# A change to a kernel

A Trainium2 kernel in raw Bass. Each change is traced through the code before it is run; then its result is given, and at the end why.

## The inputs

The reference program's inputs, by name, type and shape:

~~~text
L0_attn_x: float32 [1, 2048, 128]
L0_attn_Wq: float32 [128, 128]
L0_attn_bq: float32 [128]
L0_attn_Wk: float32 [128, 128]
L0_attn_bk: float32 [128]
L0_attn_Wv: float32 [128, 128]
L0_attn_bv: float32 [128]
L0_attn_Wo: float32 [128, 128]
L0_attn_bo: float32 [128]
L0_attn_decay_params: float32 [16, 2]
L0_attn_mix_weights: float32 [16, 2]
L0_ffn_g1: float32 [128]
L0_ffn_g2: float32 [128]
L0_ffn_Wq: float32 [128, 128]
L0_ffn_Wkc: float32 [32, 128]
L0_ffn_Wvc: float32 [32, 128]
L0_ffn_Wo: float32 [128, 128]
L0_ffn_Wr: float32 [8, 128]
L0_ffn_expert_bias: float32 [8]
L0_ffn_sW1: float32 [128, 128]
L0_ffn_sW2: float32 [128, 128]
L0_ffn_sW3: float32 [128, 128]
L0_ffn_eW1: float32 [8, 128, 128]
L0_ffn_eW2: float32 [8, 128, 128]
L0_ffn_eW3: float32 [8, 128, 128]
L1_attn_W_in: float32 [128, 128]
L1_attn_W_k: float32 [256, 128]
L1_attn_W_v: float32 [256, 128]
L1_attn_W_q: float32 [256, 128]
L1_attn_W_beta: float32 [256, 128]
L1_attn_b_beta: float32 [8, 32]
L1_attn_W_out: float32 [128, 256]
L1_ffn_rms_w: float32 [128]
L1_ffn_gate_w: float32 [64, 128]
L1_ffn_w13: float32 [64, 128, 128]
L1_ffn_w2: float32 [64, 64, 128]
L1_ffn_sw_gate: float32 [128, 64]
L1_ffn_sw_up: float32 [128, 64]
L1_ffn_sw_down: float32 [64, 128]
~~~

## The kernel

This version passes the check below. Parts that the changes do not touch are left out, as marked.

~~~python
from contextlib import ExitStack
import numpy as np
import concourse.bass as bass
from concourse import mybir
F32 = mybir.dt.float32
BF16 = mybir.dt.bfloat16
ALU = mybir.AluOpType
ACT = mybir.ActivationFunctionType
AX = mybir.AxisListType
P = 128
D = 128
T = 2048
NT = T // P
QT = 512
NQ = T // QT
GW = 2 * QT - P
LEAST = -3.0e38
SPLIT_K = (0, 0, 1, 0, 1, 2)
SPLIT_Q = (0, 1, 0, 2, 1, 0)
class Links:
    def __init__(self, engine, sem):
        self.engine, self.sem, self.n = engine, sem, 0
    def __call__(self, ins):
        ins.then_inc(self.sem, 1)
        self.n += 1
        self.engine.wait_ge(self.sem, self.n)
class Shared:
    pass
class Room:
    def __init__(self, nc, ctx, tag):
        self.nc, self.ctx, self.tag = nc, ctx, tag
        ctx.enter_context(nc.cleanup_on_exit())
    def sb(self, name, shape, dt=F32):
        return self.ctx.enter_context(self.nc.sbuf_tensor(f"{self.tag}_{name}", shape, dt))
    def psum(self):
        return self.ctx.enter_context(self.nc.psum_tensor(f"{self.tag}_ps", [P, 8, QT], F32))
    def sem(self, name):
        return self.nc.alloc_semaphore(name=f"{self.tag}_{name}")
# ... lines 39 to 52 left out
def constants(nc, S, dram):
    with ExitStack() as ctx:
        R = Room(nc, ctx, "c")
# ... lines 56 to 58 left out
        def _(sp):
            for n, dst in (("bv", S.bv), ("bo", S.bo), ("rb", S.rbias)):
                sp.dma_start(dst[:, :], dram[n].partition_broadcast(P)).then_inc(loaded, 16)
            sp.wait_ge(loaded, 48)
# ... lines 63 to 81 left out
def prepare(nc, S, dram):
    with ExitStack() as ctx:
        R = Room(nc, ctx, "p")
# ... lines 85 to 87 left out
        W = R.sb("W", [P, 6, D])
# ... lines 89 to 102 left out
        NA = 32
# ... lines 104 to 119 left out
        def _(act):
# ... lines 121 to 133 left out
            for n in range(NA):
# ... lines 135 to 139 left out
                if par is None:
                    ins = nc.scalar.activation(out, src, ACT.Copy)
                elif n // 4 == 1:
                    ins = nc.scalar.activation(out, src, ACT.Copy, scale=par)
                else:
# ... lines 145 to 147 left out
        def _(pe):
# ... lines 149 to 156 left out
            for n in range(NA):
# ... lines 158 to 160 left out
                if kind < 2:
# ... lines 162 to 166 left out
                    continue
                if kind == 2 and c == 0:
                    pe.wait_ge(wd_ready, 1)
                if kind < 6:
# ... lines 171 to 189 left out
        def _(dve):
# ... lines 191 to 213 left out
                    def dup(c):
                        return pdup[0:1, c, :].rearrange("p (h n d) -> p h n d", n=2, d=8)[:, :, n, :]
# ... lines 216 to 224 left out
            dve.wait_ge(xn_ready, 1)
            normalise(nc, dve, link, S.xn, nx, tmp, st, False, 1e-6, squares, roots, 1).then_inc(nx_ready, 1)
            dve.wait_ge(w_loaded, 16 * 7)
            for c in range(4):
# ... lines 229 to 242 left out
def pieces(nc, S):
    with ExitStack() as ctx:
        R = Room(nc, ctx, "d")
# ... lines 246 to 251 left out
        def ge(h, n):
            return full[:, h % 2, n * GW:(n + 1) * GW]
# ... lines 254 to 261 left out
        def rows(n):
            return 32 if jobs[n][:2] == (2, "k") else P
        @block.gpsimd
        def _(pool):
            nc.gpsimd.iota(up, [[1, T]], base=0, channel_multiplier=0, allow_small_or_imprecise_dtypes=True).then_inc(iotas, 1)
            nc.gpsimd.iota(down, [[-1, T]], base=T - 1, channel_multiplier=0, allow_small_or_imprecise_dtypes=True).then_inc(iotas, 1)
            nc.gpsimd.iota(dist[:, :], [[1, GW]], base=-(QT - P), channel_multiplier=-1, allow_small_or_imprecise_dtypes=True).then_inc(iotas, 1)
            for n in range(len(jobs)):
                r = rows(n)
                pool.wait_ge(high, n + 1)
                if n >= 2:
                    pool.wait_ge(low, n - 1)
                nc.gpsimd.tensor_tensor(rest[0:r, n % 2, :], full[0:r, n % 2, :], cut[0:r, n % 2, 0, :], ALU.subtract).then_inc(rested, 1)
# ... lines 275 to 286 left out
            def cut_middle(n):
                r = rows(n)
                act.wait_ge(rested, n + 1)
                if n >= 2:
                    act.wait_ge(piece_written[1][n % 2], 16 * (n // 2))
                    act.wait_ge(low, n - 1)
                nc.scalar.activation(cut[0:r, n % 2, 1, :], rest[0:r, n % 2, :], ACT.Copy).then_inc(middle, 1)
# ... lines 294 to 304 left out
        def _(dve):
# ... lines 306 to 317 left out
            def finish(n):
                dve.wait_ge(middle, n + 1)
                r = rows(n)
                if n >= 2:
                    dve.wait_ge(piece_written[2][n % 2], 16 * (n // 2))
                nc.vector.tensor_tensor(cut[0:r, n % 2, 2, :], rest[0:r, n % 2, :], cut[0:r, n % 2, 1, :], ALU.subtract).then_inc(low, 1)
            for n, (i, kind, v) in enumerate(jobs):
# ... lines 325 to 330 left out
                if i == 2:
                    r = rows(n)
                    ins = [nc.vector.tensor_scalar(f[0:r], (S.KF if kind == "k" else S.QF)[0:r, :],
                                                   1.0 if kind == "k" else S.scale_f, None, ALU.mult)]
                elif kind == "k":
                    q0, q1 = QT * v, QT * v + QT
                    if v == 0:
# ... lines 338 to 341 left out
                    ins.append(nc.vector.tensor_copy(f[:, q0:q1], S.K2[:, i, q0:q1]))
                    if q1 < T:
                        ins.append(nc.vector.tensor_tensor(f[:, q1:T], S.K2[:, i, q1:T], fw[:, i, 1:T - q1 + 1], ALU.mult))
                elif v == 1:
                    ins = [nc.vector.tensor_scalar(f, S.Q2[:, i, :], S.cols[:, 8:9], None, ALU.mult)]
                else:
                    part = fw[:, i, 0:QT] if v == 0 else rv[:, i, T - QT:T]
                    ins = [nc.vector.scalar_tensor_tensor(f.rearrange("p (a b) -> p a b", b=QT), S.Q2[:, i, :].rearrange("p (a b) -> p a b", b=QT),
                                                          S.cols[:, 6 + i:7 + i], part.unsqueeze(1).to_broadcast([P, NQ, QT]),
                                                          ALU.mult, ALU.mult)]
                ins[-1].then_inc(made, 1)
                if n >= 2:
                    finish(n - 2)
            finish(len(jobs) - 2)
            finish(len(jobs) - 1)
        @block.sync
        def _(sp):
            for h in range(16):
                sp.wait_ge(g_ready, h + 1)
                sp.dma_start(S.GD[h, :, :], g[:, h % 3, :]).then_inc(mask_written[h % 3], 16)
            def store(n, c):
                i, kind, v = jobs[n]
                sp.wait_ge((high, middle, low)[c], n + 1)
                if i == 2:
                    dst = (S.KDF if kind == "k" else S.QDF)[c, :, :]
                else:
                    dst = (S.KD if kind == "k" else S.QD)[v, c, P * i:P * i + P, :]
                sp.dma_start(dst, cut[0:rows(n), n % 2, c, :]).then_inc(piece_written[c][n % 2], 16)
            for n in range(len(jobs)):
                store(n, 0)
                if n >= 1:
                    store(n - 1, 1)
                    store(n - 1, 2)
            store(len(jobs) - 1, 1)
            store(len(jobs) - 1, 2)
            for m in range(3):
                sp.wait_ge(mask_written[m], 16 * len(range(m, 16, 3)))
            for m in range(2):
                for c in range(3):
                    sp.wait_ge(piece_written[c][m], 16 * len(jobs[m::2]))
class Attention:
    LEAD, LAG, PSLOTS, NEAR_LATE = 24, 5, 16, 4
    A_BANKS = (0, 1, 2, 3) * 4
    B_BANKS = (4, 5) * 8
    SUMS_AT, TURN_AT, NORM_AT = 5, 6, 8
    MAX_AT, ROWS_AT, SHIFT_AT, SPREAD_AT, SPREAD_KEEP_AT = 7, 10, 11, 13, 14
    def __init__(self, heads, dv, width, decayed):
        self.heads, self.dv, self.W, self.decayed = heads, dv, width, decayed
        self.rows = [96] if decayed else [96, 96]
        self.near_steps = (1, 4, 8, 11) if decayed else ()
        self.groups = P // width
        self.pairs = heads // 2
    def key_blocks(self, i):
        if not self.decayed:
            return [(kb, False) for kb in range(NT)]
        near = list(range(4 * i, 4 * i + 4))
        far = [kb for kb in range(NT) if kb not in near]
        return [(near.pop(0), True) if s in self.near_steps else (far.pop(0), False) for s in range(NT)]
    def variant(self, i, t):
        return 0 if not self.decayed else (0 if t < i else 1 if t == i else 2)
def attention(nc, S, a):
    W, dv = a.W, a.dv
    NS, NV, NN = len(a.rows), (3 if a.decayed else 1), len(a.near_steps)
    NF = NT - NN
    TILES = 2 * NQ
    BODY = TILES * NT
    with ExitStack() as ctx:
        R = Room(nc, ctx, "t" if a.decayed else "u")
        K = [R.sb(f"K{i}", [P, NS, T], BF16) for i in range(NQ if a.decayed else 1)]
        Q = [R.sb(f"Q{i}", [P, NS, NV, QT], BF16) for i in range(NQ)]
        if a.decayed:
            G, V = R.sb("G", [P, 2, GW]), R.sb("V", [P, 2, NT, W])
            T1, T2 = R.sb("T1", [P, 2, QT]), R.sb("T2", [P, 2, QT])
            junk, mb = R.sb("junk", [P, 2, QT]), R.sb("mb", [P, 2, QT])
        E = R.sb("E", [P, a.PSLOTS, QT])
        mx = R.sb("mx", [P, 2, 4, 4])
        nm, nm16, nm_parts = R.sb("nm", [P, 4]), R.sb("nm16", [P, 4], BF16), R.sb("nm_parts", [P, 2, 4, 2])
        O4 = R.sb("O4", [P, QT])
        rc = R.sb("rc", [P, 4])
        ps = R.psum()
        PV_BANK, MISC = 6, 7
        def since(banks, s):
            return next(d for d in range(1, NT + 1) if banks[(s - d) % NT] == banks[s % NT])
        set_up, started = R.sem("set_up"), R.sem("started")
        tile_loaded = [R.sem(f"tile_loaded{i}") for i in range(NQ)]
        keys_loaded = R.sem("keys_loaded")
        mask_loaded, v_copied = [R.sem(f"mask_loaded{i}") for i in range(2)], R.sem("v_copied")
        a_scored, a_reduced = R.sem("a_scored"), R.sem("a_reduced")
        max_cut, max_ready, row_ready, shift_ready = (R.sem(n) for n in ("max_cut", "max_ready", "row_ready", "shift_ready"))
        spread_ready, spread_kept = R.sem("spread_ready"), R.sem("spread_kept")
        b_scored, near_masked, near_shifted = R.sem("b_scored"), R.sem("near_masked"), R.sem("near_shifted")
        near_exp, far_exp, pv_done = R.sem("near_exp"), R.sem("far_exp"), R.sem("pv_done")
        o_kept, o_turned, o_inverse, o_normed = (R.sem(n) for n in ("o_kept", "o_turned", "o_inverse", "o_normed"))
        block = ctx.enter_context(nc.Block())
        per_load = 16 * (12 if a.decayed else 6)
        def counts(b):
            tile, s = divmod(b, NT)
            near = sum(x < s for x in a.near_steps)
            return tile * NN + near, tile * NF + s - near
        def wait(engine, sem, hp, per_pair, count):
            if not isinstance(hp, int) or hp * per_pair + count > 0:
                engine.wait_ge(sem, hp * per_pair + count)
        def over_pairs(engine, emit):
            emit(0, False)
            if a.pairs > 2:
                with engine.Fori(1, a.pairs - 1) as hp:
                    emit(hp, False)
            emit(a.pairs - 1, True)
        def next_tile(hp, u):
            return (hp, u + 1) if u < TILES - 1 else (hp + 1, 0)
        def last_tile(hp, u):
            return (hp, u - 1) if u else (hp - 1, TILES - 1)
        def any_before(hp, u):
            return u > 0 or not isinstance(hp, int) or hp > 0
        @block.sync
        def _(sp):
            if not a.decayed:
                for r in range(6):
                    st, q = divmod(r, 3)
                    sp.dma_start(K[0][32 * q:32 * q + 32, st, :], S.KDF[SPLIT_K[r], :, :]).then_inc(keys_loaded, 16)
            def load(hp, u):
                i = u % NQ
                h = hp * 2 + u // NQ
                wait(sp, b_scored, hp, BODY, NT * (u - NQ + 1))
                for r in range(6):
                    if a.decayed:
                        sp.dma_start(K[i][16 * r:16 * r + 16, 0, :], S.KD[i, SPLIT_K[r], bass.ds(h * 16, 16), :]).then_inc(tile_loaded[i], 16)
                        sp.dma_start(Q[i][16 * r:16 * r + 16, 0, :, :],
                                     S.QD[:, SPLIT_Q[r], bass.ds(h * 16, 16), QT * i:QT * i + QT].rearrange("v r c -> r v c")).then_inc(tile_loaded[i], 16)
                    else:
                        st, q = divmod(r, 3)
                        sp.dma_start(Q[i][32 * q:32 * q + 32, st, 0, :], S.QDF[SPLIT_Q[r], bass.ds(h * 32, 32), QT * i:QT * i + QT]).then_inc(tile_loaded[i], 16)
            def mask(hp, par):
                if a.decayed:
                    wait(sp, near_masked, hp, TILES * NN, (par - 1) * NQ * NN)
                    sp.dma_start(G[:, par, :], S.GD[bass.ds(hp * 2 + par, 1), :, :].rearrange("a p c -> (a p) c")).then_inc(mask_loaded[par], 16)
            def emit(hp, last):
                if isinstance(hp, int) and hp == 0:
                    mask(0, 0)
                    for u in range(NQ):
                        load(0, u)
                mask(hp, 1)
                for u in range(NQ, TILES):
                    load(hp, u)
                if not last:
                    mask(hp + 1, 0)
                    for u in range(NQ):
                        load(hp + 1, u)
            over_pairs(sp, emit)
        @block.tensor
        def _(pe):
            def score_a(hp, n):
                u, j, t = n // NT, n // 4 % 4, n % 4
                i = u % NQ
                if n % NT == 0:
                    wait(pe, tile_loaded[i], hp, 2 * per_load, per_load * (u // NQ + 1))
                wait(pe, a_reduced, hp, BODY, n - since(a.A_BANKS, n) + 1)
                kk = K[i if a.decayed else 0]
                nc.tensor.matmul(ps[:, a.A_BANKS[n % NT], :], Q[i][0:96, 0, a.variant(i, t), P * j:P * j + P],
                                 kk[0:96, 0, QT * t:QT * t + QT], start=True, stop=True).then_inc(a_scored, 1)
            def rows_of_max(hp, u):
                wait(pe, max_ready, hp, 2 * TILES, 2 * u + 2)
                wait(pe, o_normed, hp, TILES, u - 1)
                for j in range(4):
                    ins = nc.tensor.matmul(ps[0:2, MISC, P * j:P * j + P], nm_parts[:, u % 2, j, :],
                                           S.ident[:, :], start=True, stop=True)
                ins.then_inc(row_ready, 1)
            def spread(hp, u):
                if a.decayed:
                    wait(pe, shift_ready, hp, TILES, u + 1)
                    nc.tensor.matmul(ps[:, MISC, :], S.spread[0:98, :], Q[u % NQ][0:98, 0, 0, :], start=True, stop=True).then_inc(spread_ready, 1)
            def score_b(hp, b):
                u, s = divmod(b, NT)
                i = u % NQ
                kb, _ = a.key_blocks(i)[s]
                ago = b - since(a.B_BANKS, b)
                was_near = ago % NT in a.near_steps
                cn, cf = counts(ago)
                if was_near:
                    wait(pe, near_masked, hp, TILES * NN, cn + 1)
                else:
                    wait(pe, far_exp, hp, TILES * NF, cf + 1)
                if s == 0:
                    wait(pe, shift_ready, hp, TILES, u + 1)
                kk = K[i if a.decayed else 0]
                for st in range(NS):
                    rows = 98 if st == NS - 1 else 96
                    ins = nc.tensor.matmul(ps[:, a.B_BANKS[b % NT], :], kk[0:rows, st, P * kb:P * kb + P],
                                           Q[i][0:rows, st, a.variant(i, kb // 4), :], start=st == 0, stop=st == NS - 1)
                ins.then_inc(b_scored, 1)
            def times_v(hp, b):
                u, s = divmod(b, NT)
                kb, near = a.key_blocks(u % NQ)[s]
                cn, cf = counts(b)
                if near:
                    wait(pe, near_exp, hp, TILES * NN, cn + 1)
                else:
                    wait(pe, far_exp, hp, TILES * NF, cf + 1)
                if s == 0:
                    wait(pe, o_kept, hp, TILES, u)
                    if a.decayed and u % NQ == 0:
                        wait(pe, v_copied, hp, 2, u // NQ + 1)
                g = s % a.groups
                v = V[:, u // NQ, kb, :] if a.decayed else S.Vcp[:, kb, :]
                nc.tensor.matmul(ps[W * g:W * g + W, PV_BANK, :], v, E[:, b % a.PSLOTS, :],
                                 start=s < a.groups, stop=s >= NT - a.groups).then_inc(pv_done, 1)
            def turn(hp, u, last=False):
                wait(pe, o_kept, hp, TILES, u + 1)
                if last:
                    wait(pe, o_normed, hp, TILES, u)
                elif a.decayed:
                    wait(pe, spread_kept, hp, TILES, u + 2)
                for j in range(4):
                    ins = nc.tensor.matmul(ps[:, MISC, W * j:W * j + W], O4[:, P * j:P * j + P],
                                           (S.selo if W == 32 else S.selo2)[:, :], start=True, stop=True)
                ins.then_inc(o_turned, 1)
            def emit(hp, last):
                if isinstance(hp, int) and hp == 0:
                    pe.wait_ge(set_up, 1)
                    if not a.decayed:
                        pe.wait_ge(keys_loaded, 16 * 6)
                    for n in range(NT):
                        score_a(0, n)
                    rows_of_max(0, 0)
                    for n in range(NT, a.LEAD):
                        score_a(0, n)
                    spread(0, 0)
                for b in range(BODY):
                    u, s = divmod(b, NT)
                    n = b + a.LEAD
                    if n < BODY:
                        score_a(hp, n)
                    elif not last:
                        score_a(hp + 1, n - BODY)
                    score_b(hp, b)
                    for done in range(b - a.LAG - 3, b - a.LAG + 1) if s % 4 == 0 else ():
                        if done >= 0:
                            times_v(hp, done)
                        elif any_before(hp, 0):
                            times_v(hp - 1, done + BODY)
                    if s == a.TURN_AT and any_before(hp, u):
                        turn(*last_tile(hp, u))
                    if not (last and u == TILES - 1):
                        if s == a.ROWS_AT:
                            rows_of_max(*next_tile(hp, u))
                        if s == a.SPREAD_AT:
                            spread(*next_tile(hp, u))
                if last:
                    for b in range(BODY - a.LAG - 3, BODY):
                        times_v(hp, b)
                    turn(hp, TILES - 1, True)
            over_pairs(pe, emit)
        @block.vector
        def _(dve):
            def reduce_a(hp, n):
                u, j, t = n // NT, n // 4 % 4, n % 4
                i = u % NQ
                if a.decayed and n % (NQ * NT) == 0:
                    wait(dve, mask_loaded[u // NQ], hp, 16, 16)
                wait(dve, a_scored, hp, BODY, n + 1)
                src, m = ps[:, a.A_BANKS[n % NT], :], mx[:, u % 2, j, t:t + 1]
                if a.decayed and t == i:
                    o = QT - P - P * j
                    wait(dve, a_reduced, hp, BODY, n - 4)
                    dve.nop(nofuse=True)
                    ins = nc.vector.tensor_tensor_reduce(junk[:, j % 2, :], src, G[:, u // NQ, o:o + QT], 1.0, LEAST, ALU.mult, ALU.max, m)
                else:
                    ins = nc.vector.tensor_reduce(m, src, AX.X, ALU.max)
                ins.then_inc(a_reduced, 1)
            def finish_max(hp, u):
                wait(dve, a_reduced, hp, BODY, NT * (u + 1))
                wait(dve, max_ready, hp, 2 * TILES, 2 * u)
                nc.vector.tensor_reduce(nm[:, :], mx[:, u % 2, :, :], AX.X, ALU.max, negate=True).then_inc(max_cut, 1)
                wait(dve, max_cut, hp, 2 * TILES, 2 * u + 1)
                nc.vector.tensor_copy(nm16[:, :], nm[:, :]).then_inc(max_cut, 1)
                wait(dve, max_cut, hp, 2 * TILES, 2 * u + 2)
                wait(dve, row_ready, hp, TILES, u - 1)
                nc.vector.tensor_copy(nm_parts[:, u % 2, :, 0:1], nm16[:, :].unsqueeze(2)).then_inc(max_ready, 1)
                nc.vector.tensor_tensor(nm_parts[:, u % 2, :, 1:2], nm[:, :].unsqueeze(2), nm16[:, :].unsqueeze(2), ALU.subtract).then_inc(max_ready, 1)
            def mask_b(hp, b):
                u, s = divmod(b, NT)
                kb, _ = a.key_blocks(u % NQ)[s]
                cn, _ = counts(b)
                wait(dve, b_scored, hp, BODY, b + 1)
                wait(dve, near_shifted, hp, TILES * NN, cn - 1)
                o = QT - P - P * (kb - 4 * (u % NQ))
                nc.vector.tensor_tensor(T1[:, cn % 2, :], ps[:, a.B_BANKS[b % NT], :], G[:, u // NQ, o:o + QT], ALU.mult).then_inc(near_masked, 1)
            def norm(hp, u):
                h = hp * 2 + u // NQ
                i = u % NQ
                wait(dve, o_turned, hp, TILES, u + 1)
                o = ps[:, MISC, 0:4 * W].rearrange("p (j w) -> p j w", w=W)
                nc.vector.reciprocal(rc[:, :].unsqueeze(2), o[:, :, dv:dv + 1]).then_inc(o_inverse, 1)
                wait(dve, o_inverse, hp, TILES, u + 1)
                dst = (S.AO if a.decayed else S.AOF)[:, 4 * i:4 * i + 4, bass.ds(h * dv, dv)]
                nc.vector.tensor_tensor(dst, o[:, :, 0:dv], rc[:, :].unsqueeze(2).to_broadcast([P, 4, dv]), ALU.mult).then_inc(o_normed, 1)
            def values_of(hp, par):
                if a.decayed:
                    wait(dve, pv_done, hp, BODY, (par - 1) * BODY // 2)
                    src = S.Vp[:, :, bass.ds(hp * 2 + par, 1), :].rearrange("p t a w -> p t (a w)")
                    nc.vector.tensor_copy(V[:, par, :, :], src).then_inc(v_copied, 1)
            def emit(hp, last):
                if isinstance(hp, int) and hp == 0:
                    for i in range(NQ):
                        nc.vector.memset(Q[i][96:98, NS - 1, :, :], 0.0).then_inc(started, 1)
# ... lines 647 to 653 left out
                    finish_max(0, 0)
                    for n in range(NT, a.LEAD):
                        reduce_a(0, n)
                for b in range(BODY):
                    u, s = divmod(b, NT)
                    n = b + a.LEAD
                    if n < BODY:
                        reduce_a(hp, n)
                    elif not last:
                        reduce_a(hp + 1, n - BODY)
                    if s in a.near_steps:
                        mask_b(hp, b)
                    if s == a.NORM_AT and any_before(hp, u):
                        norm(*last_tile(hp, u))
                    if b == a.LAG + 4:
                        values_of(hp, 1)
                    if b == BODY // 2 + a.LAG + 4 and not last:
                        values_of(hp + 1, 0)
                    if s == a.MAX_AT and not (last and u == TILES - 1):
                        finish_max(*next_tile(hp, u))
                if last:
# ... lines 675 to 677 left out
        def _(pool):
            def emit(hp, last):
                for b in range(BODY):
                    u, s = divmod(b, NT)
                    if s in a.near_steps:
                        cn, _ = counts(b)
                        wait(pool, near_masked, hp, TILES * NN, cn + 1)
                        wait(pool, spread_kept, hp, TILES, u + 1)
                        wait(pool, near_exp, hp, TILES * NN, cn - 1)
                        nc.gpsimd.tensor_tensor(T2[:, cn % 2, :], T1[:, cn % 2, :], mb[:, u % 2, :], ALU.add).then_inc(near_shifted, 1)
            if a.decayed:
                over_pairs(pool, emit)
        @block.scalar
        def _(act):
            def slot(hp, b):
                wait(act, pv_done, hp, BODY, b - a.PSLOTS + 1)
                return E[:, b % a.PSLOTS, :]
            def shift(hp, u):
                wait(act, row_ready, hp, TILES, u + 1)
                for v in ((0, 2) if a.decayed else (0,)):
                    ins = nc.scalar.activation(Q[u % NQ][96:98, NS - 1, v, :], ps[0:2, MISC, :], ACT.Copy)
                ins.then_inc(shift_ready, 1)
            def keep_spread(hp, u):
                if a.decayed:
                    wait(act, spread_ready, hp, TILES, u + 1)
                    wait(act, near_shifted, hp, TILES * NN, NN * (u - 1))
                    nc.scalar.activation(mb[:, u % 2, :], ps[:, MISC, :], ACT.Copy).then_inc(spread_kept, 1)
            def keep_sums(hp, u):
                wait(act, pv_done, hp, BODY, NT * (u + 1))
                wait(act, o_turned, hp, TILES, u)
                nc.scalar.activation(O4[:, :], ps[:, PV_BANK, :], ACT.Copy).then_inc(o_kept, 1)
            def emit(hp, last):
                if isinstance(hp, int) and hp == 0:
                    shift(0, 0)
                    keep_spread(0, 0)
                for b in range(BODY):
                    u, s = divmod(b, NT)
                    if s == a.SUMS_AT and any_before(hp, u):
                        keep_sums(*last_tile(hp, u))
                    if s not in a.near_steps:
                        out = slot(hp, b)
                        wait(act, b_scored, hp, BODY, b + 1)
                        nc.scalar.activation(out, ps[:, a.B_BANKS[b % NT], :], ACT.Exp).then_inc(far_exp, 1)
                    if s - a.NEAR_LATE in a.near_steps:
                        bn = b - a.NEAR_LATE
                        cn, _ = counts(bn)
                        out = slot(hp, bn)
                        wait(act, near_shifted, hp, TILES * NN, cn + 1)
                        nc.scalar.activation(out, T2[:, cn % 2, :], ACT.Exp).then_inc(near_exp, 1)
                    if not (last and u == TILES - 1):
                        if s == a.SHIFT_AT:
                            shift(*next_tile(hp, u))
                        if s == a.SPREAD_KEEP_AT:
                            keep_spread(*next_tile(hp, u))
                if last:
                    keep_sums(hp, TILES - 1)
            over_pairs(act, emit)
def transposed(nc, pe, ps, bank, src, tiles, ident):
    for j, t in enumerate(tiles):
        ins = nc.tensor.transpose(ps[:, bank, j * P:(j + 1) * P], src[:, t, :], ident[:, :])
    return ins
def choose_two(nc, link, prob, rev, first, second, key, val, E):
    wide = [P, NT, E]
    for n, hot in ((0, first), (1, second)):
        link(nc.vector.tensor_reduce(val[:, n, :], prob[:, :, :], AX.X, ALU.max))
        link(nc.vector.tensor_tensor(key[:, :, :], prob[:, :, :], val[:, n, :].unsqueeze(2).to_broadcast(wide), ALU.is_equal))
        link(nc.vector.tensor_tensor(key[:, :, :], key[:, :, :], rev[:, 0:E].unsqueeze(1).to_broadcast(wide), ALU.mult))
        link(nc.vector.tensor_reduce(val[:, 2, :], key[:, :, :], AX.X, ALU.max))
        link(nc.vector.tensor_tensor(hot[:, :, :], key[:, :, :], val[:, 2, :].unsqueeze(2).to_broadcast(wide), ALU.is_equal))
        if n == 0:
            link(nc.vector.scalar_tensor_tensor(prob[:, :, :].rearrange("p t e -> p (t e)"), hot[:, :, :].rearrange("p t e -> p (t e)"), -2.0,
                                                prob[:, :, :].rearrange("p t e -> p (t e)"), ALU.mult, ALU.add))
def mixture0(nc, S, dram):
    E, NE = 8, 9
    with ExitStack() as ctx:
        R = Room(nc, ctx, "m")
        AT = R.sb("AT", [P, T])
        AFT = R.sb("AFT", [P, T])
# ... lines 756 to 776 left out
        STEPS = NE * NQ
        @block.sync
        def _(sp):
            sp.dma_start(WoT[:, :], dram["WoT"]).then_inc(loaded, 16)
            sp.dma_start(fWoT[:, :], dram["fWoT"]).then_inc(loaded, 16)
            sp.dma_start(WrT[:, :], dram["WrT"]).then_inc(loaded, 16)
            for w, n in ((W1, "eW1"), (W3, "eW3"), (W2, "eW2")):
                for e in range(NE):
                    sp.dma_start(w[:, e, :], dram[n][e, :, :]).then_inc(loaded, 16)
            for t in range(NT):
                sp.dma_start(x[:, t, :], dram["x"][t * P:(t + 1) * P, :]).then_inc(x_loaded, 16)
        @block.gpsimd
        def _(pool):
            nc.gpsimd.iota(rev[:, :], [[-1, E]], base=E, channel_multiplier=0, allow_small_or_imprecise_dtypes=True).then_inc(rev_ready, 1)
# ... lines 791 to 837 left out
            def up(n):
                e, c = divmod(n, NQ)
                if n >= 2:
                    pe.wait_ge(h_ready, n - 1)
                for k, w in ((0, W1), (1, W3)):
                    ins = nc.tensor.matmul(ps[:, 2 * (n % 2) + k, :], w[:, e, :], AT[:, c * QT:(c + 1) * QT], start=True, stop=True)
                ins.then_inc(up_done, 1)
            def down(n):
                e, c = divmod(n, NQ)
                pe.wait_ge(h_ready, n + 1)
                if n >= 2:
                    pe.wait_ge(summed, n - 1)
                for j in range(4):
                    ins = nc.tensor.matmul(ps[:, 5 + n % 2, j * P:(j + 1) * P], h[:, n % 2, j * P:(j + 1) * P], W2[:, e, :], start=True, stop=True)
                ins.then_inc(down_done, 1)
# ... lines 853 to 858 left out
        def _(dve):
# ... lines 860 to 868 left out
            dve.wait_ge(added, 8)
            normalise(nc, dve, link, y, nx, tmp, st, False, 1e-6, squares, roots, 0).then_inc(nx_ready, 1)
            dve.wait_ge(rev_ready, 1)
            dve.wait_ge(routed, 1)
# ... lines 873 to 890 left out
            def hidden(n):
                dve.wait_ge(gated, n + 1)
                if n >= 2:
                    dve.wait_ge(down_done, n - 1)
                nc.vector.tensor_tensor(h[:, n % 2, :], gate[:, n % 2, :], ps[:, 2 * (n % 2) + 1, :], ALU.mult).then_inc(h_ready, 1)
            def add_up(n):
                e, c = divmod(n, NQ)
                dve.wait_ge(down_done, n + 1)
                if n >= NQ:
                    dve.wait_ge(summed, n - NQ + 1)
                for j in range(4):
                    t = 4 * c + j
                    ins = nc.vector.scalar_tensor_tensor(y[:, t, :], ps[:, 5 + n % 2, j * P:(j + 1) * P], share[:, t, e:e + 1], y[:, t, :],
                                                         ALU.mult, ALU.add)
                ins.then_inc(summed, 1)
# ... lines 906 to 917 left out
HN = H1 * N1
E1, I1 = 64, 64
PAIRS = E1 // 2 + 1
CAPACITY = 128
def prepare1(nc, S, dram):
    with ExitStack() as ctx:
        R = Room(nc, ctx, "r")
# ... lines 925 to 936 left out
        before = R.sb("before", [P, P])
# ... lines 938 to 974 left out
        def _(pool):
            nc.gpsimd.iota(rev[:, :], [[-1, E1]], base=E1, channel_multiplier=0, allow_small_or_imprecise_dtypes=True).then_inc(pool_made, 1)
            nc.gpsimd.memset(ones[:, :], 1.0).then_inc(pool_made, 1)
            nc.gpsimd.memset(rows[:, :], 0.5).then_inc(pool_made, 1)
            pool.wait_ge(pool_made, 3)
            nc.gpsimd.affine_select(out=before[:, :], in_=ones[:, :], compare_op=ALU.is_gt, fill=0.0,
                                    base=0, pattern=[[1, P]], channel_multiplier=-1).then_inc(pool_made, 1)
            nc.gpsimd.affine_select(out=rows[:, :], in_=rows[:, :], compare_op=ALU.is_gt, fill=0.0,
                                    base=1, pattern=[[0, T]], channel_multiplier=-1).then_inc(pool_made, 1)
            pool.wait_ge(pool_made, 5)
# ... lines 985 to 1021 left out
        def _(pe):
# ... lines 1023 to 1043 left out
            for n in range(16):
                if 2 <= n < 10:
                    pe.wait_ge(kq_kept, n - 1)
                elif n >= 10:
                    pe.wait_ge(k_kept, n - 9)
                for j in range(2):
# ... lines 1050 to 1054 left out
            for n in range(2):
                nc.tensor.matmul(ps[:, 6 + n, :], before[:, :], hot2[:, 8 * n:8 * n + 8, :], start=True, stop=False)
                ins = nc.tensor.matmul(ps[:, 6 + n, :], ones[:, :], key[:, 8 * n:8 * n + 8, :], start=False, stop=True)
            ins.then_inc(placed, 1)
            pe.wait_ge(shares_ready, 1)
# ... lines 1060 to 1065 left out
        def _(dve):
# ... lines 1067 to 1070 left out
            dve.wait_ge(n_ready, 1)
            normalise(nc, dve, link, S.xn, nm, tmp, st, False, 1e-6, squares, roots, 1).then_inc(m_ready, 1)
            dve.wait_ge(pool_made, 5)
            dve.wait_ge(routed, 1)
# ... lines 1075 to 1116 left out
def recurrence(nc, S, dram):
    C = 32
    TURN = 2 * C
    TURNS = T // TURN
    TAKE_AT = (0, 9, C, C + 9)
    TAKES = 8
    GATE_AT = (3, 12, C + 3, C + 12)
    GATES = 8
    SUM_AT = 16
    X_BANK, DOWN_BANK = 2, 4
    with ExitStack() as ctx:
        R = Room(nc, ctx, "w")
        SQ = S.SQ
        K, Qb = R.sb("K", [P, 2, 2, C, N1 + 1]), R.sb("Qb", [P, 2, 2, C, N1])
        KP = R.sb("KP", [P, 2, 2, C, N1])
        St = R.sb("St", [P, 2, 2, C, N1 + 1])
        PR = R.sb("PR", [P, 2, C, N1])
        J, ND = R.sb("J", [P, 2, N1 + 1]), R.sb("ND", [P, 2, 2, C])
        W = R.sb("W", [P, 3 * P])
# ... lines 1136 to 1148 left out
        def wait(engine, sem, turn, per_turn, count):
            if not isinstance(turn, int) or turn * per_turn + count > 0:
                engine.wait_ge(sem, turn * per_turn + count)
        def over_turns(engine, emit):
            emit(0)
            with engine.Fori(1, TURNS - 1) as turn:
                emit(turn)
            emit(TURNS - 1)
        def first(turn):
            return isinstance(turn, int) and turn == 0
        def last(turn):
            return isinstance(turn, int) and turn == TURNS - 1
        @block.sync
        def _(sp):
            def keys(turn, c):
                for g in range(2):
                    wait(sp, x_made[g], turn, TURN, C * (c - 1))
                for g in range(2):
                    for q in range(4):
                        sp.dma_start(K[32 * q:32 * q + 32, c % 2, g, :, :].rearrange("p t c -> p (t c)"),
                                     S.KN[4 * g + q, bass.ds(turn * TURN + C * c, C), :].rearrange("t c -> (t c)").partition_broadcast(32)).then_inc(k_loaded[c % 2], 16)
            def queries(turn, c):
                wait(sp, sq_multiplied, turn, 4, 2 * (c - 1))
                for g in range(2):
                    for q in range(4):
                        sp.dma_start(Qb[32 * q:32 * q + 32, c % 2, g, :, :].rearrange("p t c -> p (t c)"),
                                     S.QN[4 * g + q, bass.ds(turn * TURN + C * c, C), :].rearrange("t c -> (t c)").partition_broadcast(32)).then_inc(q_loaded[c % 2], 16)
            def experts(turn):
                wait(sp, down_done, turn, 4, 0)
                pair = bass.ds(turn, 1)
                sp.dma_start(W[:, :], dram["experts"][pair, :, :].rearrange("a p c -> (a p) c")).then_inc(w_loaded, 16)
                for half in range(2):
                    row = S.ST[bass.ds(turn * 2 + half, 1), :].rearrange("a t -> (a t)")
                    sp.dma_start(share[64 * half:64 * half + 64, :], row.partition_broadcast(64)).then_inc(w_loaded, 16)
            def emit(turn):
                if first(turn):
                    keys(0, 0)
                    experts(0)
                    queries(0, 0)
                keys(turn, 1)
                queries(turn, 1)
                if not last(turn):
                    keys(turn, 2)
                    queries(turn, 2)
                experts(turn + 1)
            over_turns(sp, emit)
        @block.vector
        def _(dve):
# ... lines 1197 to 1212 left out
            def sum_piece(turn, c, n):
                if n == 0:
                    wait(dve, sq_multiplied, turn, 4, 2 * (c + 1))
                    wait(dve, sq_placed, turn, 2, c - 1)
                nc.vector.tensor_reduce(SQc[:, c, :, n:n + 1], PR[:, :, n:n + 1, :], AX.X, ALU.add).then_inc(sq_summed, 1)
            def gate(turn, c, n):
                if n == 0:
                    wait(dve, taken, turn, 4 * TAKES, TAKES * c + TAKES // 2)
                    wait(dve, h_ready, turn, 4, c - 1)
                part = slice(QT // GATES * n, QT // GATES * (n + 1))
                nc.vector.scalar_tensor_tensor(ga[:, c % 2, part], th[:, c % 2, part], 1.0, ps[:, 0, part],
                                               ALU.add, ALU.mult).then_inc(gate_made, 1)
            def filling(turn, s, g):
                for c, at in enumerate(GATE_AT):
                    if at <= s < at + GATES // 2:
                        gate(turn, c, 2 * (s - at) + g)
                n = 2 * (s % C - SUM_AT) + g
                if 0 <= n < C and not (first(turn) and s < C):
                    if s < C:
                        sum_piece(turn - 1, 1, n)
                    else:
                        sum_piece(turn, 0, n)
            def emit(turn):
                if first(turn):
                    dve.wait_ge(state_set, 2)
                for s in range(TURN):
                    step(turn, s, [lambda: filling(turn, s, 0), lambda: filling(turn, s, 1)])
# ... lines 1240 to 1247 left out
        def _(act):
            def piece(turn, c, n):
                kind, quarter = divmod(n, 4)
                if n == 0:
                    wait(act, up_done, turn, 8, 2 * c + 2)
                    wait(act, gate_made, turn, 4 * GATES, GATES * (c - 1))
                elif n == 4:
                    wait(act, h_ready, turn, 4, c - 1)
                part = slice(P * quarter, P * (quarter + 1))
                nc.scalar.activation((th, up)[kind][:, c % 2, part], ps[:, kind, part], (ACT.Tanh, ACT.Copy)[kind],
                                     scale=(0.5, 1.0)[kind]).then_inc(taken, 1)
# ... lines 1259 to 1280 left out
        def _(pool):
            def values(turn, c):
                for g in range(2):
                    wait(pool, x_made[g], turn, TURN, C * (c - 1) + 1)
                    nc.gpsimd.tensor_copy(St[:, c % 2, g, :, N1:N1 + 1], S.vT[:, g, bass.ds(turn * TURN + (C * c + 1), C)].unsqueeze(2)).then_inc(v_placed, 1)
            def keys_over_beta(turn, c):
                wait(pool, k_loaded[c % 2], turn, 128, 128 * (c // 2 + 1))
                for g in range(2):
                    wait(pool, x_made[g], turn, TURN, C * (c - 1))
                    nb = S.nrb[:, g, bass.ds(turn * TURN + C * c, C)].unsqueeze(2).to_broadcast([P, C, N1])
                    nc.gpsimd.tensor_tensor(KP[:, c % 2, g, :, :], K[:, c % 2, g, :, 0:N1], nb, ALU.mult).then_inc(kp_made, 1)
            def betas(turn, c):
                for g in range(2):
                    wait(pool, tanh_done[g], turn, TURN, C * (c - 1))
                nc.gpsimd.tensor_copy(Bc[:, c % 2, :, :], S.beta[:, :, bass.ds(turn * TURN + C * c, C)]).then_inc(beta_placed, 1)
            def place_sums(turn, c):
                wait(pool, sq_summed, turn, TURN, C * (c + 1))
                nc.gpsimd.tensor_copy(SQ[:, :, bass.ds(turn * TURN + C * c, C)], SQc[:, c, :, :]).then_inc(sq_placed, 1)
            def times_queries(turn, c):
                wait(pool, q_loaded[c % 2], turn, 128, 128 * (c // 2 + 1))
                wait(pool, sq_summed, turn, TURN, C * c)
                for g in range(2):
                    wait(pool, tanh_done[g], turn, TURN, C * (c + 1))
                    nc.gpsimd.tensor_tensor(PR[:, g, :, :], St[:, c % 2, g, :, 0:N1], Qb[:, c % 2, g, :, :], ALU.mult).then_inc(sq_multiplied, 1)
            def hidden(turn, c):
                wait(pool, taken, turn, 4 * TAKES, TAKES * (c + 1))
                wait(pool, w_loaded, turn, 48, 48)
                nc.gpsimd.tensor_tensor(up[:, c % 2, :], up[:, c % 2, :], share[:, QT * c:QT * c + QT], ALU.mult).then_inc(up_shared, 1)
                wait(pool, up_shared, turn, 4, c + 1)
                wait(pool, gate_made, turn, 4 * GATES, GATES * (c + 1))
                wait(pool, down_done, turn, 4, c - 1)
                nc.gpsimd.tensor_tensor(h[:, c % 2, :], up[:, c % 2, :], ga[:, c % 2, :], ALU.mult).then_inc(h_ready, 1)
            def emit(turn):
# ... lines 1314 to 1320 left out
                betas(turn, 1)
                if not first(turn):
                    place_sums(turn - 1, 0)
                    times_queries(turn - 1, 1)
                keys_over_beta(turn, 1)
                hidden(turn, 0)
                hidden(turn, 1)
                if not last(turn):
                    values(turn, 2)
                    betas(turn, 2)
                if not first(turn):
                    place_sums(turn - 1, 1)
                times_queries(turn, 0)
                hidden(turn, 2)
                hidden(turn, 3)
                if not last(turn):
                    keys_over_beta(turn, 2)
            over_turns(pool, emit)
# ... lines 1339 to 1345 left out
        def _(pe):
            def ups(turn, c):
                if c == 0:
                    wait(pe, w_loaded, turn, 48, 48)
                for k, read, each in ((1, taken, TAKES), (0, gate_made, GATES)):
                    wait(pe, read, turn, 4 * each, each * c)
                    nc.tensor.matmul(ps[:, k, :], W[:, P * k:P * k + P], S.mT[:, QT * c:QT * c + QT], start=True, stop=True).then_inc(up_done, 1)
            def downs(turn, c):
                wait(pe, h_ready, turn, 4, c + 1)
                nc.tensor.matmul(ps[:, DOWN_BANK + c, :], W[:, 2 * P:3 * P], h[:, c % 2, :], start=first(turn),
                                 stop=isinstance(turn, int) and turn == TURNS).then_inc(down_done, 1)
            def emit(turn):
                for c in range(4):
                    ups(turn, c)
                    if c:
                        downs(turn, c - 1)
                downs(turn, 3)
            over_turns(pe, emit)
            emit(TURNS)
def finish(nc, S, dram, out):
    with ExitStack() as ctx:
        R = Room(nc, ctx, "f")
# ... lines 1368 to 1375 left out
        def _(sp):
            for g in range(2):
                sp.dma_start(WoutT[:, g, :], dram["WoutT"][g, :, :]).then_inc(loaded, 16)
            for n in range(4):
                sp.wait_ge(result, n + 1)
                for t in range(4 * n, 4 * n + 4):
                    sp.dma_start(out[t * P:(t + 1) * P, :], y[:, t, :]).then_inc(stored, 16)
            sp.wait_ge(stored, 16 * NT)
        @block.scalar
        def _(act):
            for g in range(2):
                nc.scalar.activation(sg[:, g, :], S.SQ[:, g, :], ACT.Silu).then_inc(sig, 1)
            for n in range(4):
                act.wait_ge(residual, n + 1)
                nc.scalar.activation(gate[:, 4 * n:4 * n + 4, :], gate[:, 4 * n:4 * n + 4, :], ACT.Silu).then_inc(silu, 1)
# ... lines 1391 to 1419 left out
def build_program(nc, dram, out, upto=99):
    ctx = ExitStack()
    with ctx:
        R = Room(nc, ctx, "s")
        S = Shared()
        S.scale_f = float(np.float32(1.0) / np.sqrt(np.float32(32.0)))
        S.KD, S.QD = nc.dram_tensor("KD", [NQ, 3, 2 * P, T], BF16).ap(), nc.dram_tensor("QD", [3, 3, 2 * P, T], BF16).ap()
        S.KDF, S.QDF = nc.dram_tensor("KDF", [3, 32, T], BF16).ap(), nc.dram_tensor("QDF", [3, P, T], BF16).ap()
        S.GD = nc.dram_tensor("GD", [16, P, GW], F32).ap()
        S.scale = float(np.float32(1.0) / np.sqrt(np.float32(8.0)))
        S.ident, S.bv, S.bo = R.sb("ident", [P, P]), R.sb("bv", [P, D]), R.sb("bo", [P, D])
        S.selo, S.selo2 = R.sb("selo", [P, 32]), R.sb("selo2", [P, 64])
        S.spread = R.sb("spread", [P, P], BF16)
        S.low_row = R.sb("low_row", [2, 1])
        S.rbias = R.sb("rbias", [P, 8])
        S.g, S.cols, S.dwb = R.sb("g", [P, 3]), R.sb("cols", [P, 10]), R.sb("dwb", [P, 2, 32])
        S.xn, S.xnT = R.sb("xn", [P, NT, D]), R.sb("xnT", [P, T])
        S.x1 = S.xnT[:, :].rearrange("p (t d) -> p t d", d=D)
        constants(nc, S, dram)
        with ExitStack() as attn:
            A = Room(nc, attn, "a")
            S.Vp, S.Vcp = A.sb("Vp", [P, NT, 16, 32]), A.sb("Vcp", [P, NT, 64])
            with ExitStack() as proj:
                B = Room(nc, proj, "q")
# ... lines 1444 to 1450 left out
            if upto != 4: attention(nc, S, Attention(16, 8, 32, True))
            attention(nc, S, Attention(4, 32, 64, False))
            if upto < 5: return
            mixture0(nc, S, dram)
        if upto < 6: return
        S.KN, S.QN = nc.dram_tensor("KN", [H1, T, N1 + 1], F32).ap(), nc.dram_tensor("QN", [H1, T, N1], F32).ap()
        S.ST = nc.dram_tensor("ST", [E1 + 2, T], F32).ap()
        S.vT, S.beta, S.nrb = R.sb("vT", [P, 2, T + 1]), R.sb("beta", [P, 2, T]), R.sb("nrb", [P, 2, T])
        S.mT = R.sb("mT", [P, T])
        prepare1(nc, S, dram)
        if upto < 7: return
        S.SQ = R.sb("SQ", [P, 2, T])
        S.mixT = S.mT
# ... lines 1464 to 1487 left out
    last = np.concatenate([i["L1_ffn_sw_gate"], empty, i["L1_ffn_sw_up"], empty,
                           np.concatenate([i["L1_ffn_sw_down"], empty.T], axis=0)], axis=1)
    a["experts"] = np.concatenate([pairs, last[None]])
    return {k: np.ascontiguousarray(v) for k, v in a.items()}
def kernel(**inputs):
    import concourse.bacc as bacc
    from concourse.bass_utils import run_bass_kernel_spmd
    arrays = layout({k: np.asarray(v) for k, v in inputs.items()})
    nc = bacc.Bacc("TRN2", target_bir_lowering=False, num_devices=1)
    dram = {n: nc.dram_tensor(f"in_{n}", a.shape, mybir.dt.from_np(a.dtype), kind="ExternalInput").ap() for n, a in arrays.items()}
    shape = inputs["L0_attn_x"].shape
    out = nc.dram_tensor("out", shape, F32, kind="ExternalOutput").ap()
    build_program(nc, dram, out[0])
    r = run_bass_kernel_spmd(nc, [{f"in_{n}": a for n, a in arrays.items()}], core_ids=[0])
    return r.results[0]["out"]
~~~

## The check

Each version is built for the chip and then run in the instruction-level simulator with its race detector on. The run must end, and the outputs must be finite and agree with the reference within bounds. A version can fail by a data race, a semaphore race, a deadlock, NaN or inf, wrong values, a read of memory that it has not written, or a refusal by the build. The simulator fills memory that was never written with NaN and refuses most reads of bytes that still belong to an earlier tile. The race detector takes semaphore waits and drains, with what follows from them, as order. Queue order serves between TensorE's matmuls and transposes, except in the row-tile case below; on another engine it does not order a compute instruction's write after an earlier compute instruction's read, whatever the distance. It also counts as data races, when nothing orders them, two engines on one PSUM bank and 32-partition quadrant, reads included; two matmuls from different row tiles of one tiling mode into one bank and quadrant; and two Pool instructions in which different Q7 cores both read or both write the same 16 partitions, the cores being counted from each operand's start partition. A wait on an engine's compute instruction covers its earlier compute instructions. Most reads of SBUF or PSUM bytes last written under another tensor's name are refused, padding included.

## Change 1, to the kernel above

~~~diff
--- before.py
+++ after.py
@@ -380,11 +380,11 @@
                 for c in range(3):
                     sp.wait_ge(piece_written[c][m], 16 * len(jobs[m::2]))
 class Attention:
-    LEAD, LAG, PSLOTS, NEAR_LATE = 24, 5, 16, 4
-    A_BANKS = (0, 1, 2, 3) * 4
-    B_BANKS = (4, 5) * 8
-    SUMS_AT, TURN_AT, NORM_AT = 5, 6, 8
-    MAX_AT, ROWS_AT, SHIFT_AT, SPREAD_AT, SPREAD_KEEP_AT = 7, 10, 11, 13, 14
+    LEAD, LAG, PSLOTS, NEAR_LATE = 24, 9, 16, 4
+    A_BANKS = (0, 1, 2) * 5 + (1,)
+    B_BANKS = (3, 4, 5) * 5 + (4,)
+    MAX_AT, ROWS_AT, SHIFT_AT, SPREAD_AT, SPREAD_KEEP_AT = 7, 8, 9, 11, 12
+    SUMS_AT, TURN_AT, NORM_AT = 10, 13, 15
     def __init__(self, heads, dv, width, decayed):
         self.heads, self.dv, self.W, self.decayed = heads, dv, width, decayed
         self.rows = [96] if decayed else [96, 96]
@@ -501,7 +501,7 @@
                                  kk[0:96, 0, QT * t:QT * t + QT], start=True, stop=True).then_inc(a_scored, 1)
             def rows_of_max(hp, u):
                 wait(pe, max_ready, hp, 2 * TILES, 2 * u + 2)
-                wait(pe, o_normed, hp, TILES, u - 1)
+                wait(pe, o_normed, hp, TILES, u - 2)
                 for j in range(4):
                     ins = nc.tensor.matmul(ps[0:2, MISC, P * j:P * j + P], nm_parts[:, u % 2, j, :],
                                            S.ident[:, :], start=True, stop=True)
@@ -545,12 +545,12 @@
                 v = V[:, u // NQ, kb, :] if a.decayed else S.Vcp[:, kb, :]
                 nc.tensor.matmul(ps[W * g:W * g + W, PV_BANK, :], v, E[:, b % a.PSLOTS, :],
                                  start=s < a.groups, stop=s >= NT - a.groups).then_inc(pv_done, 1)
-            def turn(hp, u, last=False):
+            def turn(hp, u, last=False, over=0):
                 wait(pe, o_kept, hp, TILES, u + 1)
                 if last:
                     wait(pe, o_normed, hp, TILES, u)
-                elif a.decayed:
-                    wait(pe, spread_kept, hp, TILES, u + 2)
+                else:
+                    wait(pe, spread_kept if a.decayed else shift_ready, hp, TILES, u + 3 - over)
                 for j in range(4):
                     ins = nc.tensor.matmul(ps[:, MISC, W * j:W * j + W], O4[:, P * j:P * j + P],
                                            (S.selo if W == 32 else S.selo2)[:, :], start=True, stop=True)
@@ -579,13 +579,13 @@
                             times_v(hp, done)
                         elif any_before(hp, 0):
                             times_v(hp - 1, done + BODY)
-                    if s == a.TURN_AT and any_before(hp, u):
-                        turn(*last_tile(hp, u))
                     if not (last and u == TILES - 1):
                         if s == a.ROWS_AT:
                             rows_of_max(*next_tile(hp, u))
                         if s == a.SPREAD_AT:
                             spread(*next_tile(hp, u))
+                    if s == a.TURN_AT and any_before(hp, u):
+                        turn(*last_tile(hp, u), over=int(last and u == TILES - 1))
                 if last:
                     for b in range(BODY - a.LAG - 3, BODY):
                         times_v(hp, b)
~~~

### Trace

1. The diff, hunk by hunk.
 - Constants: LAG goes from 5 to 9. A_BANKS becomes banks 0, 1, 2 with a closing 1, and B_BANKS becomes 3, 4, 5 with a closing 4. ROWS/SHIFT/SPREAD/KEEP move to s = 8/9/11/12, and SUMS/TURN/NORM to 10/13/15.
 - `rows_of_max`: the `o_normed` wait drops from u - 1 to u - 2 (MISC, bank 7).
 - `turn`: gains `over`. The non-final branch waits on `spread_kept` (decayed) or `shift_ready` (not decayed) at u + 3 - over.
 - PE `emit`: `turn` moves after `rows_of_max` and `spread`, and passes over=1 in the very last tile.

2. Do the A banks stay safe? The indices are 0,1,2 repeated five times, then index 15 = 1. `since` gives d = 4 at index 0 (previous 12), 2 at index 1 (previous 15), 4 at index 2 (previous 14), 2 at index 15 (previous 13), and 3 elsewhere. The line `wait(pe, a_reduced, hp, BODY, n - since(a.A_BANKS, n) + 1)` therefore covers `reduce_a` of the exact last user. PE at step b needs DVE at step b - 2 or earlier, so no cycle arises.

3. Do the B banks? The distances are the same. At b = 0 of pair 0, ago = -4, `counts(-4)` gives cf = -4, and the wait is dropped because -3 is not positive. At b = 4, ago = 1 is near, so `near_masked` is awaited. At b = 15, ago = 13 is far, so `far_exp` is awaited. Each bank's only reader is the one awaited. Banks 0-2, 3-5, 6 and 7 are disjoint.

4. LAG = 9 with 16 E slots: could this deadlock? At s % 4 == 0 PE issues `times_v` for b - 12 to b - 9. ACT at b needs `times_v(b - 16)`, issued by PE step b - 4 at the latest, and that step's `score_b` needs only older exps. `near_exp` for step x is produced at ACT step x + 4, inside the lag. The tail starts at BODY - 12; the last loop batch, at BODY - 4, covers BODY - 16 to BODY - 13, so nothing is skipped or doubled.

5. PV bank. `times_v(16u-1)` is issued at s = 8 of tile u, `keep_sums(u-1)` runs at ACT s = 10, and `times_v(16u)` at PE s = 12 waits for `o_kept` u. O4 is protected by `wait(act, o_turned, hp, TILES, u)`, met by the turn at s = 13 one tile earlier. The order of s = 8, 10, 12, 13 is consistent.

6. MISC in a middle tile u.
 - s = 8: `rows_of_max(u+1)` waits `o_normed` >= u - 1, which covers `norm(u-2)`, run by DVE at s = 15 of tile u - 1.
 - s = 9: ACT shift reads.
 - s = 11: spread writes after `shift_ready`.
 - s = 12: ACT `keep_spread` reads.
 - s = 13: `turn(u-1)` waits `spread_kept` u + 2, the count `keep_spread(u+1)` reaches; not decayed, `shift_ready` u + 2, from `shift(u+1)`.
 - s = 15: DVE `norm(u-1)` reads.

 So `turn(u-1)` is ordered after the previous DVE read, `norm(u-2)`, by `rows_of_max(u+1)` standing ahead of it on the same PE queue, among other waits. Middle tiles close by that line.

7. The start. `rows_of_max(0,1)` has no positive `o_normed` count, and MISC was last read by ACT `keep_spread(0,0)` or `shift(0,0)`. By s = 8, `score_b(3)` has awaited `far_exp` of step 0, which ACT issues after those reads; a wait on an engine's compute instruction covers its earlier compute instructions. In tile 1, `rows_of_max(0,2)` has no turn behind it yet, and ACT's tile-0 reads are covered by later `far_exp` waits. A pair boundary gives `turn(hp-1, 7)` a count of hp*8 + 2, reached by `shift(hp,1)` or `keep_spread(hp,1)`. This holds.

8. The last tile: TILES = 8, u = 7, last pair. `if not (last and u == TILES - 1):` skips `rows_of_max` and `spread`. Then `turn(hp, 6)` with over = 1 waits `o_kept` 7 and count 6 + 3 - 1 = 8, which `shift(7)` or `keep_spread(7)` reached in tile 6, so there is no hang. The question is what orders this write of MISC after `norm(hp, 5)`, which DVE runs at s = 15 of tile 6. The last `rows_of_max` was (hp, 7) at s = 8 of tile 6 and asked only `o_normed` >= 5, meaning norms 0 to 4 of the pair. `norm(5)` makes the count 6, and PE has not awaited that.

9. Is there another PE wait on DVE after `norm(5)`? In the decayed call, yes: in tile 7 `score_b` at s = 4 has ago = 1 and waits `near_masked` for step 1 of tile 7, which DVE issues after tile 6's s = 15. That call closes.

10. In the non-decayed call `near_steps` is (), so each `score_b` waits only on ACT's `far_exp` and on `shift_ready`. `score_a` ends with n = 127 at b = 103, which is tile 6, s = 7, so its `a_reduced` waits lie before `norm(5)`. `times_v` waits `far_exp` and `o_kept`; its `v_copied` wait is for the decayed call only. Indirect paths through ACT: `slot` and `keep_sums` wait `pv_done` and `o_turned`, exps wait `b_scored`, and `shift` waits `row_ready`, all raised by PE. The SP loads wait `b_scored`. Pool emits nothing. No chain returns from DVE after `norm(5)`.

11. The pair of accesses follows. DVE's `norm(1, 5)` reads `ps[:, MISC, 0:4 * W]`, first in `reciprocal` and then in the multiply. PE's `turn(1, 6)` writes `ps[:, MISC, W * j:W * j + W]`, with W = 64, the same 256 columns on all 128 partitions. Their distance, from s = 15 of tile 6 to s = 13 of tile 7, is only time. DVE's own wait, `o_turned` 6, orders the read after `turn(5)`, not before `turn(6)`. The Trainium skill's PSUM page says two engines must be kept apart per bank and quadrant by semaphores, since the hardware does not arbitrate.

12. Did the earlier placement leave the same gap? There `rows_of_max(7)` asked `o_normed` >= 6, and `norm(5)` came at s = 8 of tile 6, before the rows at s = 10; so `turn(6)` was ordered. The relaxed count removes that guard, and nothing in the last tile replaces it.

13. Remaining places. `rc` and the output slices stay on DVE behind `o_inverse`. `nm_parts` parity is guarded by `row_ready` u - 1. The final `turn(hp, 7, True)` waits `o_normed` 7. DVE's closing lines 675 to 677 are left out, but they follow `norm(5)` and cannot order PE's `turn(1, 6)`.

14. Weighing: no cycle, no unwritten read and no illegal operand appeared. One fault stands: in the non-decayed attention's last tile, a PE write to bank 7 that no semaphore orders after DVE's `norm(5)` reads. A detector built on wait order should report it on every schedule. The forecast is a data race on the MISC bank.

Verdict before the run: it fails with a data race (chance of passing: 6 in 100).

### Result

The version failed with a data race.

~~~text
PsumBankConflict: PSUM bank conflict (core 0): PE WRITE(u_ps) and the earlier DVE READ(u_ps) both use PSUM bank 7, partitions 0-31, and nothing orders them: the earlier instruction is DVE instruction #2436 and engine PE is only synchronized with DVE instructions through #2434.
Prior Instruction I-12155 : DVE TensorTensor wait:S[u_o_inverse]>=14 out=[dt.float32@a_AOF_set+608:[[2048, 128], [128, 4], [1, 32]]] in=[dt.float32@u_ps_set+3584:[[4096, 128], [64, 4], [1, 32]], dt.float32@u_rc_set:[[4, 128], [1, 4], [0, 32]]] op=AluOpType.mult  update:S[u_o_normed]++1
Current Instruction I-11398 :  PE Matmult wait:S[u_shift_ready]>=16 out=[dt.float32@u_ps_set+3584:[[4096, 128], [1, 64]]] in=[dt.float32@s_selo2_set:[[64, 128], [1, 64]], dt.float32@u_O4_set:[[512, 128], [1, 128]]] start_tensor_calc=True stop_tensor_calc=True tile_size=(128, 128) tile_position=(0, 0) 
~~~

## Trying a fix

Steps 8 to 11 found this fault: `u_o_inverse>=14` marks `norm(1, 5)`, DVE #2436, and `u_shift_ready>=16` marks `turn(1, 6)` on bank 7, while PE has synchronized only through #2434. The last tile's turn must itself await `o_normed` 14; the relaxed `rows_of_max` count may stay.

~~~diff
--- before.py
+++ after.py
@@ -548,7 +548,7 @@
             def turn(hp, u, last=False, over=0):
                 wait(pe, o_kept, hp, TILES, u + 1)
-                if last:
+                if last or over:
                     wait(pe, o_normed, hp, TILES, u)
-                else:
+                if not last:
                     wait(pe, spread_kept if a.decayed else shift_ready, hp, TILES, u + 3 - over)
                 for j in range(4):
~~~

`turn(1, 6)` now awaits `o_normed` 8 + 6 = 14, the increment of `norm(1, 5)`. That norm needs only `turn(1, 5)`, one tile earlier on PE, so no cycle arises. The same wait orders the next overwrite of `rc` through `o_turned`, a reuse with the same gap. Other turns keep their waits. The remaining risk is a fault in the new banks or lag that the first report hid; the recounted distances show none. Chance of passing: 90 in 100.

The patched version passed the check.

The pass confirms that awaiting `o_normed` 14 orders the reported pair; the patched version was not run on a chip. The patch cures the fault and keeps the change. The decayed call gets the wait too, where `near_masked` already supplied the order. The same wait could stand in PE's `emit` before the `turn` call. The order of `rc` was not tested alone.

## Why change 1 failed

The deciding rule is the check's: two engines on one PSUM bank and quadrant need an order made by semaphore waits or drains. The Trainium skill's PSUM page agrees, since the hardware does not arbitrate. Before the change, `rows_of_max(1, 7)` asked `u - 1`, which covers `norm(1, 5)`, and stood ahead of `turn(1, 6)` on PE's queue; now it asks `u - 2`, which stops at `norm(1, 4)`, and the last tile has no further `rows_of_max`. A run on a chip can go wrong, by a collision if the two accesses overlap or by overwritten sums if the write comes first.

The trace in hindsight. Steps 8 and 10 decided it, and they hold.

Step 11 is false in "the same 256 columns": `turn` writes 4 × 64 = 256, but `norm` uses `0:dv` and `dv:dv+1`, 33 of each 64, so 132. The bank conflict does not depend on this.

Step 8 leaves out that `rows_of_max` also waits `max_ready`; that reaches `finish_max(1, 7)` at s = 7 of tile 6, still before `norm(1, 5)`.

The patched version's pass shows no fault in the banks, LAG and PV order of steps 2 to 5, all of which it keeps.

Step 13 is false about `rc`: `o_inverse` orders the multiply after the reciprocal, not the next reciprocal's write of `rc` after the earlier multiply's read. That order also came through PE's `turn`, so by the check's rule `norm(1, 6)` wrote `rc` unordered after `norm(1, 5)` read it. The message does not report this second fault and no step named it, so "One fault stands" in step 14 is false; the forecast of the try did, and the patch's wait closes it by the code.

To carry over. When the wait that guards a reused PSUM bank or buffer is weakened because another instruction on the same queue now carries the order, trace the last trip where that instruction is skipped, for each mode separately: here only the non-decayed call lacked another PE wait on DVE in the last tile.
